# A change to a kernel

A Trainium2 kernel in raw Bass. Each change is traced through the code before it is run; then its result is given, and at the end why.

## The inputs

From the reference program:

~~~python
kernel_name = 'mk_decoder_preln_d1_seqx_r4_3c2e36'
~~~

The reference program's inputs, by name, type and shape:

~~~text
x: float32 [8, 256, 512]
ctx_2048: float32 [8, 256, 512]
mask_BxSx4224_bf0: bool [8, 256, 1056]
L0_attn_w_qkv: float32 [512, 1536]
L0_attn_w_out: float32 [512, 512]
L0_xattn_wq: float32 [512, 512]
L0_xattn_wk: float32 [512, 512]
L0_xattn_wv: float32 [512, 512]
L0_xattn_wo: float32 [512, 512]
L0_ffn_wg: float32 [512, 8]
L0_ffn_W: float32 [8, 512, 512]
L0_ffn_b: float32 [8, 512]
~~~

## The kernel

This version passes the check below. Parts that the changes do not touch are left out, as marked.

~~~python
import math
from contextlib import ExitStack
import concourse.bass as bass
from concourse import mybir
F32 = mybir.dt.float32
F32R = mybir.dt.float32r
BF16 = mybir.dt.bfloat16
F16 = mybir.dt.float16
I32 = mybir.dt.int32
U32 = mybir.dt.uint32
ALU = mybir.AluOpType
ACT = mybir.ActivationFunctionType
AX = mybir.AxisListType
P = 128
B, S, D = 8, 256, 512
DC = D // P
TB = S // P
NT = B * TB
H, HD = 16, 32
HG = P // HD
G = H // HG
E = 8
STAGED = 3
# ... lines 24 to 27 left out
def free_ap(ap, offset, dims):
    return bass.AP(tensor=ap.tensor, offset=ap.offset + offset, ap=[list(ap.ap[0])] + dims)
def wait(engine, semaphore, value):
    if not isinstance(value, int) or value > 0:
        engine.wait_ge(semaphore, value)
def batch_rows(tensor, b):
    rows = tensor[b * S:(b + 1) * S, :] if isinstance(b, int) else tensor[bass.ds(b * S, S), :]
    return rows.rearrange("(t p) n -> p t n", p=P)
def three_pass(pe_matmul, out, lhs, rhs, first=True, last=True, before_low=None):
    (lh, ll), (rh, rl) = lhs, rhs
    steps = [(a, b) for a, b in zip(lh, rh)] + [(a, b) for a, b in zip(lh, rl)] + [(a, b) for a, b in zip(ll, rh)]
    for i, (a, b) in enumerate(steps):
        if before_low and i == len(lh) + len(rl):
# ... lines 41 to 51 stand in the diff
    scale = float(HD) ** -0.5
    LN_UNIT = 15.0 * math.log(2.0)
    NPROB, NPT = HG, 2 * HG
    with ExitStack() as cx:
        sb = lambda n, s, d=F32: cx.enter_context(nc.sbuf_tensor(n, s, d))
        ps = lambda n, s: cx.enter_context(nc.psum_tensor(n, s, F32))
# ... lines 58 to 68 stand in the diff
        nmax, shift = sb("nmax", [P, H, TB]), sb("shift", [P, H, TB])
        prob = sb("prob", [P, NPROB, 3 * P])
        p_part = sb("p_part", [P, NPROB, 2, 3 * P], F16)
        pt = sb("pt", [P, NPT, 2 * 3, P], F16)
# ... lines 73 to 79 stand in the diff
        job_ps = [ps(f"a_job{i}", [P, D]) for i in range(3)]
        s_ps = [ps(f"a_s{i}", [P, TB, S]) for i in range(HG)]
# ... lines 82 to 89 left out
        job_done, job_hi, job_ev = sem("a_job_done"), sem("a_job_hi"), sem("a_job_ev")
# ... lines 91 to 96 left out
        on_done, ot_hi_done, ot_done = sem("on_done"), sem("ot_hi_done"), sem("ot_done")
# ... lines 98 to 123 left out
        def next_piece(i):
            hi, lo = views["qkv"[i // DC]]
            cols = slice(i % DC * P, (i % DC + 1) * P)
            return hi[:, :, cols], lo[:, :, cols], stage[i // DC][:, :, cols]
        def wait_next_split(engine, count):
            wait(engine, next_split[0], (count + 1) // 2)
            wait(engine, next_split[1], count // 2)
        def next_low(engine, i):
            hi, lo, src = next_piece(i)
            engine.wait_ge(next_hi, i + 1)
            engine.tensor_tensor(lo, src, hi.bitcast(F32), ALU.subtract).then_inc(next_split[i % 2], 1)
        def first_ctx(i):
            if i == 0:
                hi, lo = views["kt"]
                return hi[:, :, 0:S], lo[:, :, 0:S], ctx_t_raw
            hi, lo = views["values"]
# ... lines 140 to 201 left out
        def parts_of(j, n):
            b, i = bank(j), int(j[1])
            if crossed(j, n):
                kind, i = crossed(j, n)[0], int(crossed(j, n)[1])
                hi, lo = views[{"q": "qt", "k": "kt", "v": "values"}[kind]]
# ... lines 207 to 213 left out
            hi, lo = q_part if j[0] == "q" else k_part
# ... lines 215 to 217 left out
        def _(sp):
            sp.dma_start(xin[:], batch_rows(x, 0)).then_inc(x0_in, 16)
            chunks = lambda w: w.rearrange("(c p) n -> p c n", p=P)
# ... lines 221 to 236 left out
            def slot(n, h):
# ... lines 238 to 279 left out
        def _(pool):
# ... lines 281 to 291 left out
            def v_lower_parts(j, n):
                i, half, before = int(j[1]), v_half(j), v_at(j, n)
# ... lines 294 to 307 left out
            def value_weights(i, piece):
                hi, lo, src = w_piece(piece)
# ... lines 310 to 313 left out
            def slot(n, h):
# ... lines 315 to 365 left out
        def _(act):
# ... lines 367 to 393 left out
            def slot(n, h):
                e = head_at(h, 0, n)
                if e is not None:
                    g, j = divmod(e, HG)
                    act.wait_ge(shift_done, n * H + h + 1)
                    for q, cols in ((0, slice(0, P)), (1, slice(P, 3 * P))):
                        a = nc.scalar.activation(prob[:, e % NPROB, cols], prob[:, e % NPROB, cols], ACT.Exp, scale=-1.0,
                                                 bias=shift[:, e, q:q + 1], accum_out=rsum[:, g, q, j:j + 1])
# ... lines 402 to 438 left out
        def _(pe):
            def job(j, n):
                b, i = bank(j), int(j[1])
                toks = slice(i * P, (i + 1) * P)
                chunks = range(DC)
# ... lines 444 to 471 left out
                elif j[0] in "uw":
                    hi, lo, _ = w_piece(j[0])
# ... lines 474 to 481 left out
                else:
                    hi, lo, _ = w_piece(j)
# ... lines 484 to 487 left out
            def scores(g, n):
# ... lines 489 to 491 left out
                products = ((0, 0), (0, 1), (1, 0))
                for q in range(TB):
                    for a, z in products:
                        for j in range(HG):
                            rows = slice(j * HD, (j + 1) * HD)
# ... lines 497 to 531 left out
            def slot(n, h):
# ... lines 533 to 550 left out
        def _(dve):
# ... lines 552 to 570 left out
            def split_lo(piece):
                dve.wait_ge(w_split_hi, PIECES.index(piece) + 1)
                hi, lo, src = w_piece(piece)
                nc.vector.tensor_tensor(lo, src, hi.bitcast(F32), ALU.subtract).then_inc(w_split, 1)
            def evac(j, n):
                if j in LATE:
                    dve.wait_ge(job_done, job_at(j, n) + 1)
                    dve.wait_ge(xr_in, 16 * n)
                    rows = xr[:, int(j[1]), :]
# ... lines 580 to 584 left out
                hi, lo, src = parts_of(j, n)
# ... lines 586 to 597 left out
            def slot(n, h):
                s = head_at(h, 0, n)
                if s is not None:
                    dve.wait_ge(s_done, n * H + (s // HG + 1) * HG)
                    wait(dve, p_done, n * H + h - NPROB + 1)
# ... lines 603 to 610 left out
                if t is not None:
                    dve.wait_ge(p_hi_done, n * H + h - LO_LAG + 1)
                    nc.vector.tensor_tensor(p_part[:, t % NPROB, 1, :], prob[:, t % NPROB, :], p_part[:, t % NPROB, 0, :],
                                            ALU.subtract).then_inc(p_done, 1)
# ... lines 615 to 632 left out
                if i is not None:
                    hi, lo, src = first_ctx(i)
                    dve.wait_ge(ctx_hi, i + 1)
                    nc.vector.tensor_tensor(lo, src, hi.bitcast(F32), ALU.subtract).then_inc(ctx_split, 1)
# ... lines 637 to 642 left out
            for h in range(H):
                slot(0, h)
            with dve.Fori(1, B - 2) as n:
                for h in range(H):
                    slot(n, h)
            for n in (B - 2, B - 1, B):
                for h in range(H if n < B else H + LO_JOB_LAG):
                    slot(n, h)
# ... lines 651 to 657 stand in the diff
        self.table = nc.dram_tensor("slots", [self.ROWS, 2], I32).ap()
        self.logits = sb("logits", [P, TB, E])
        self.lmax, self.diff, self.eq = sb("lmax", [P, TB]), sb("diff", [P, TB, E]), sb("eq", [P, TB, E])
        self.ex, self.gsum = sb("ex", [P, TB, E]), sb("gsum", [P, TB])
        self.rank_i, self.rank = sb("rank_i", [P, E], I32), sb("rank", [P, E])
        self.best, self.onehot = sb("best", [P, TB]), sb("onehot", [P, TB, E], BF16)
        self.before, self.ones = sb("before", [P, P], BF16), sb("ones", [P, P], BF16)
        self.next_i, self.next = sb("next_i", [P, E], I32), sb("next", [P, E])
        self.place, self.slot, self.slot_i = sb("place", [P, TB, E]), sb("slot", [P, TB]), sb("slot_i", [P, TB], U32)
        self.entry = sb("entry", [P, TB, 2], I32)
        self.token = sb("token", [P, TB])
        self.ranks_ps = cx.enter_context(nc.psum_tensor("r_ranks", [P, TB + 1, E], F32))
# ... lines 670 to 676 stand in the diff
        nc.gpsimd.memset(self.ones[:], 1.0).then_inc(self.consts, 1)
        nc.gpsimd.iota(self.rank_i[:], pattern=[[-1, E]], base=E, channel_multiplier=0).then_inc(self.consts, 1)
        nc.gpsimd.iota(self.next_i[:], pattern=[[self.SLOTS_OF, E]], base=0, channel_multiplier=0).then_inc(self.consts, 1)
        nc.gpsimd.iota(self.entry[:, :, 0], pattern=[[P, TB]], base=0, channel_multiplier=1).then_inc(self.token_done, 1)
        pool.wait_ge(self.consts, 4)
        pool.wait_ge(self.token_done, 1)
        nc.gpsimd.tensor_copy(self.rank[:], self.rank_i[:]).then_inc(self.consts, 1)
        nc.gpsimd.tensor_copy(self.next[:], self.next_i[:]).then_inc(self.consts, 1)
# ... lines 685 to 687 left out
    def choose(self, nc, dve, n):
        done = n * self.STEPS
        over_e = lambda t: free_ap(t, 0, [[1, TB], [0, E]])
        nc.vector.tensor_reduce(self.lmax[:], self.logits[:], AX.X, ALU.max).then_inc(self.step, 1)
        dve.wait_ge(self.step, done + 1)
        nc.vector.tensor_tensor(self.diff[:], self.logits[:], over_e(self.lmax[:]), ALU.subtract).then_inc(self.diff_done, 1)
        nc.vector.tensor_tensor(self.eq[:], self.logits[:], over_e(self.lmax[:]), ALU.is_equal).then_inc(self.step, 1)
        dve.wait_ge(self.step, done + 2)
        nc.vector.tensor_tensor(self.eq[:], self.eq[:], free_ap(self.rank[:], 0, [[0, TB], [1, E]]), ALU.mult)\
            .then_inc(self.step, 1)
        dve.wait_ge(self.step, done + 3)
        nc.vector.tensor_reduce(self.best[:], self.eq[:], AX.X, ALU.max).then_inc(self.step, 1)
# ... lines 700 to 709 stand in the diff
        act.wait_ge(self.diff_done, n + 1)
        nc.scalar.activation(self.ex[:], self.diff[:], ACT.Exp).then_inc(self.ex_done, 1)
    def count(self, nc, pe, n):
        pe.wait_ge(self.onehot_done, n + 1)
        out, oh = self.ranks_ps, self.onehot
        nc.tensor.matmul(out[:, 0, :], self.before[:], oh[:, 0, :], start=True, stop=True)
        for t in range(TB):
            nc.tensor.matmul(out[:, t + 1, :], self.ones[:], oh[:, 0, :], start=True, stop=False)
            m = nc.tensor.matmul(out[:, t + 1, :], (self.before if t + 1 < TB else self.ones)[:], oh[:, 1, :],
                                 start=False, stop=True)
        m.then_inc(self.ranks_done, 1)
    assert TB == 2
    def place_tokens(self, nc, dve, n):
        done = n * self.STEPS
# ... lines 724 to 735 stand in the diff
        pool.wait_ge(self.slot_done, n + 1)
        pool.sem_inc(tick, 1)
        for t in range(TB):
            pool.indirect_dma_start(self.table, bass.IndirectOffsetOnAxis(ap=self.slot_i[:, t:t + 1], axis=0),
                                    self.entry[:, t, :], None).then_inc(self.entries_in, 16)
    def next_tokens(self, nc, pool, tick, n):
        pool.wait_ge(self.entries_in, (n + 1) * 16 * TB)
        pool.sem_inc(tick, 1)
        nc.gpsimd.tensor_scalar(self.token[:], self.token[:], float(S), None, ALU.add).then_inc(self.consts, 1)
        pool.wait_ge(self.consts, n + self.CONSTS + 1)
        pool.sem_inc(tick, 1)
        nc.gpsimd.tensor_copy(self.entry[:, :, 0], self.token[:]).then_inc(self.token_done, 1)
class Blocks:
    COUNT = NT + E - 1
    AHEAD, LOOK = 4, 3
    RX = 6
# ... lines 752 to 754 left out
    def __init__(self, nc, cx, x2n, stage):
        sb = lambda n, s, d=F32: cx.enter_context(nc.sbuf_tensor("k_" + n, s, d))
        sem = lambda n: cx.enter_context(nc.semaphore("k_" + n))
        self.x2n, self.stage = x2n, stage
        columns = self.COUNT + self.LOOK
        self.upto = sb("upto", [P, E, E])
        self.full_i, self.full = sb("full_i", [P, NT], I32), sb("full", [P, NT])
        self.block_i, self.block_no = sb("block_i", [P, columns], I32), sb("block_no", [P, columns])
        self.first_i, self.first = sb("first_i", [P, E], I32), sb("first", [P, E])
        self.number, self.over = sb("number", [P, E]), sb("over", [P, E, NT])
        self.blocks, self.cum, self.end = sb("blocks", [P, E]), sb("cum", [P, E, E]), sb("end", [P, E])
        self.reach, self.known = sb("reach", [P, 1 + E]), sb("known", [P, E])
        self.skip, self.more, self.base = sb("skip", [P, E - 1]), sb("more", [P, E - 1]), sb("base", [P, self.REST])
        self.past, self.at = sb("past", [P, self.REST, E]), sb("at", [P, self.REST, E - 1])
        self.at_sum, self.owner = sb("at_sum", [P, self.REST]), sb("owner", [P, self.REST])
        self.at_i, self.owner_i = sb("at_i", [P, columns], I32), sb("owner_i", [P, columns], I32)
        self.tab, self.gather_no = sb("tab", [P, columns, 2], I32), sb("gather_no", [P, self.RX, 1], U32)
        self.consts, self.step = sem("consts"), sem("step")
        self.known_done, self.at_done, self.owner_done = sem("known_done"), sem("at_done"), sem("owner_done")
        self.tab_in, self.rows_in = ([sem(f"{n}{i}") for i in range(self.RX)] for n in ("tab_in", "rows_in"))
        self.first_no_done = sem("first_no_done")
        self.steps = 0
# ... lines 777 to 790 left out
    def then(self, dve, instruction):
        self.steps += 1
        instruction.then_inc(self.step, 1)
        dve.wait_ge(self.step, self.steps)
# ... lines 795 to 845 left out
    def entries(self, sp, table, i, k):
# ... lines 847 to 851 left out
        place = self.tab[:, m, :] if isinstance(m, int) else self.tab[:, bass.ds(m, 1), :].rearrange("p o c -> p (o c)")
        sp.dma_start(place, table[bass.ds(row, P), :]).then_inc(self.tab_in[k % self.RX], 16)
    def rows(self, k, columns):
        place, part = divmod(k % self.RX, self.RX // STAGED)
        first_column = part * 2 * D
        return self.stage[place][:].rearrange("p c n -> p (c n)")[:, first_column + columns.start:
                                                                  first_column + columns.stop]
    def gather(self, pool, tick, k, batches):
        pool.sem_inc(tick, 1)
        pool.indirect_dma_start(self.rows(k, slice(0, 2 * D)), None, self.x2n[0:batches * S, :],
                                bass.IndirectOffsetOnAxis(ap=self.gather_no[:, k % self.RX, :], axis=0),
                                bounds_check=batches * S - 1, oob_is_err=False).then_inc(self.rows_in[k % self.RX], 16)
    def first_gather(self, nc, pool, tick, experts, k):
        if k % (self.RX // STAGED) == 0:
            experts.wait_split(pool, experts.last_in(k // (self.RX // STAGED)))
        pool.wait_ge(self.tab_in[k], 16)
        nc.gpsimd.tensor_copy(self.gather_no[:, k, :], self.tab[:, k, 0:1]).then_inc(self.first_no_done, 1)
# ... lines 869 to 910 stand in the diff
    RING = 7
    KEYS = 2 * S
    KC = KEYS // P
    with ExitStack() as cx:
        sb = lambda n, s, d=F32: cx.enter_context(nc.sbuf_tensor("b_" + n, s, d))
        sem = lambda n: cx.enter_context(nc.semaphore("b_" + n))
        wo_raw = bias_sb[:, 0:DC * D].rearrange("p (c n) -> p c n", c=DC)
        views = cross_views(experts)
        wt_hi, wt_lo = ({n: views[n][part] for n in CROSS_PLACES} for part in range(2))
        (kt_hi, kt_lo), (xt_hi, xt_lo), (qt_hi, qt_lo) = views["kt"], views["xt"], views["qt"]
        (v_hi, v_lo), (pt_hi, pt_lo), (ot_hi, ot_lo) = views["values"], views["pt"], views["ot"]
        wg_sb = sb("wg", [P, DC, E])
        flat = stage[CONTEXTS][:].rearrange("p c n -> p (c n)")
        cin = flat[:, 0:TB * D].rearrange("p (t n) -> p t n", t=TB)
        cin_t = flat[:, TB * D:].rearrange("p (c n) -> p c n", c=DC)
# ... lines 926 to 930 left out
        prob = sb("prob", [P, TB, KEYS])
# ... lines 932 to 936 left out
        ring = [cx.enter_context(nc.psum_tensor(f"b_bank{i}", [P, D], F32)) for i in range(RING)]
# ... lines 938 to 944 left out
        job_done, job_hi, job_ev = sem("job_done"), sem("job_hi"), sem("job_ev")
# ... lines 946 to 951 left out
        LAST = "s0 s1 p0 p1 o0 o1 o2 o3 y0 y1 Y0 l0 Y1 l1".split()
# ... lines 953 to 956 left out
        def count(j, n, kind):
            return n * len(kind(ORDER)) + kind(order(n)).index(j)
        done_at = lambda j, n: count(j, n, list) + 1
        ev_at = lambda j, n: count(j, n, ev_jobs) + 1
# ... lines 961 to 965 left out
        def bank(j, n):
            return ring[order(n).index(j) % RING]
        def parts_of(j, n):
            b, i = bank(j, n), int(j[-1])
            toks = slice(i * P, (i + 1) * P)
            chunked = b[:, :].rearrange("p (c n) -> p c n", c=DC)
# ... lines 972 to 975 left out
            return {"X": lambda: (xt_hi[:, :, toks], xt_lo[:, :, toks], chunked),
# ... lines 977 to 979 left out
                    "p": lambda: (pt_hi[:, 2 * i:2 * i + 2, :], pt_lo[:, 2 * i:2 * i + 2, :],
                                  b[:, :].rearrange("p (c n) -> p c n", c=2)),
# ... lines 982 to 993 stand in the diff
            load_ctx_t(1)
            sp.dma_start(wo_raw, chunks(wo)).then_inc(wo_in, 16)
            sp.dma_start(cin, batch_rows(ctx, 1)).then_inc(c_in, 16)
            sp.wait_ge(x1_out, 16 * (B - 1))
            sp.dma_start(xin[:], batch_rows(x1, 2)).then_inc(x_in, 16)
# ... lines 999 to 1008 stand in the diff
                        sp.wait_ge(xn_ready, n * TB)
                        sp.dma_start(xin[:], batch_rows(x1, n + 2)).then_inc(x_in, 16)
# ... lines 1011 to 1014 left out
                sp.wait_ge(job_ev, ev_at("y1", n))
                sp.dma_start(batch_rows(x2n[:, 0:D], n), x2_sb[:]).then_inc(x2_out, 16)
                if more:
                    sp.dma_start(xr[:], batch_rows(x1, n + 1)).then_inc(xr_in, 16)
# ... lines 1019 to 1021 left out
            with sp.Fori(1, B - 2) as n:
# ... lines 1023 to 1040 stand in the diff
        def _(pool):
            nc.gpsimd.memset(expo[:], -0.5).then_inc(consts, 1)
# ... lines 1043 to 1056 left out
            nc.gpsimd.tensor_tensor(wt_lo["o"], wo_raw, wt_hi["o"].bitcast(F32), ALU.subtract).then_inc(wo_split, 1)
# ... lines 1058 to 1066 left out
                routing.next_tokens(nc, pool, tick_pool, n - 1)
            experts.low(nc.gpsimd, 0)
# ... lines 1069 to 1079 stand in the diff
            def rstd_tile(t):
                pool.wait_ge(ln3_dve, (B - 1) * 5 + 3 * (t + 1))
                nc.gpsimd.tensor_tensor(rstd[:, 1, t:t + 1], veps[:, 1, t:t + 1], expo[:, t:t + 1], ALU.pow)\
                    .then_inc(ln3_rstd, 1)
            blocks.first_gather(nc, pool, tick_pool, experts, 0)
            rstd_tile(0)
# ... lines 1086 to 1092 stand in the diff
                act.wait_ge(job_done, done_at(j, n))
                hi, _, src = parts_of(j, n)
                nc.scalar.copy(hi, src).then_inc(job_hi, 1)
            def ctx_hi(k):
                act.wait_ge(c_in, 16 * k)
                nc.scalar.copy(v_hi[:, 0:TB, :], cin).then_inc(c_hi, 1)
            def ctx_t_hi(k):
                act.wait_ge(ct_in, 16 * k)
                nc.scalar.copy(kt_hi[:, :, 0:S], cin_t).then_inc(ct_hi, 1)
            def batch(n):
                for j in order(n):
                    if j[0] == "s":
                        q = int(j[1])
                        act.wait_ge(mx_done, n * TB + q + 1)
                        nc.scalar.activation(prob[:, q, :], bank(j, n)[:, :], ACT.Exp, scale=scale,
                                             bias=nmax[:, q:q + 1], accum_out=rsum[:, q:q + 1]).then_inc(ex_done, 1)
# ... lines 1109 to 1112 left out
                    for e in FREE.get((j, n), ()) if isinstance(n, int) else ():
                        experts.high(nc, act, e)
                    if j == route_after(n) and order(n) is ORDER and has_routing(n):
                        routing.exponentials(nc, act, n - 1)
                    if j == "o3" and order(n) is ORDER:
# ... lines 1118 to 1121 left out
                batch(n)
            batch(B - 2)
# ... lines 1124 to 1130 stand in the diff
            def wait_bank(j, n):
                before = order(n).index(j) - RING
# ... lines 1133 to 1142 left out
                else:
                    pe.wait_ge(job_ev, ev_at(last, of))
            def job(j, n):
# ... lines 1146 to 1148 left out
                rows = slice(i * P, (i + 1) * P)
                chunks = range(DC)
                if j[0] in "XY":
                    if j == "X0":
                        wait(pe, xn_ready, n * TB)
# ... lines 1154 to 1158 left out
                elif j[0] in "qk":
                    if j == "q0":
                        pe.wait_ge(job_ev, ev_at("X1", n))
# ... lines 1162 to 1168 left out
                elif j[0] == "s":
                    if i == 0 and not (isinstance(n, int) and n == 0):
                        pe.wait_ge(job_ev, ev_at("k3", n - 1))
# ... lines 1172 to 1183 left out
                elif j[0] == "o":
                    if i == 0:
                        pe.wait_ge(job_ev, ev_at("p1", n))
                        wait(pe, c_split, n)
# ... lines 1188 to 1191 left out
                elif j[0] == "y":
# ... lines 1193 to 1196 left out
                    hi, lo = (last_ot_hi, last_ot_lo) if order(n) is LAST else (ot_hi, ot_lo)
# ... lines 1198 to 1222 left out
        def _(dve):
# ... lines 1224 to 1243 left out
            def lo_part(j, n):
                dve.wait_ge(job_hi, hi_at(j, n))
                hi, lo, src = parts_of(j, n)
                nc.vector.tensor_tensor(lo, src, hi.bitcast(F32), ALU.subtract).then_inc(job_ev, 1)
# ... lines 1248 to 1262 left out
            def add_output(j, n):
                i = int(j[1])
                if i == 0:
                    dve.wait_ge(xr_in, 16 * (n + 1))
                    wait(dve, x2_out, 16 * n)
                    dve.wait_ge(rinv_done, n + 1)
                dve.wait_ge(job_done, done_at(j, n))
                nc.vector.scalar_tensor_tensor(x2_sb[:, i, :], bank(j, n)[:, :], rinv[:, i:i + 1], xr[:, i, :],
                                               ALU.mult, ALU.add).then_inc(job_ev, 1)
            def move_rows(j, n):
                dve.wait_ge(job_done, done_at(j, n))
                nc.vector.tensor_copy(xt3[:, :, int(j[1]) * P:(int(j[1]) + 1) * P],
                                      bank(j, n)[:, :].rearrange("p (c n) -> p c n", c=DC)).then_inc(job_ev, 1)
            def move_logits(j, n):
                dve.wait_ge(job_done, done_at(j, n))
                nc.vector.tensor_copy(routing.logits[:, int(j[1]), :], bank(j, n)[:, 0:E]).then_inc(job_ev, 1)
            def batch(n):
                of = {"s": scores_max, "y": add_output, "Y": move_rows, "l": move_logits}
                for j in order(n):
                    of.get(j[0], lo_part)(j, n)
                    if j == route_after(n) and has_routing(n):
                        dve.wait_ge(job_ev, ev_at("l1", n - 1))
# ... lines 1285 to 1295 left out
                    if j == "y1":
                        dve.wait_ge(job_ev, ev_at("y1", n))
                        dve.sem_inc(tick, 1)
                        norm_stats(1, n, x2_sb, ln3_dve)
                    if j == "k1":
                        wait(dve, xn3_out, 16 * n)
# ... lines 1302 to 1305 left out
            def tile_stats(t, n):
                first = n * 5 + 3 * t
                dve.wait_ge(job_ev, ev_at(f"y{t}", n))
# ... lines 1309 to 1314 left out
                nc.vector.tensor_scalar(veps[:, 1, t:t + 1], mv[:, 1, t, 1:2], EPS, None, ALU.add).then_inc(ln3_dve, 1)
            def tile_apply(t, n):
                if t == 0:
                    wait(dve, xn3_out, 16 * n)
                dve.wait_ge(ln3_rstd, n + 1 + t)
                nc.vector.tensor_scalar(xn3_sb[:, t, :], x2_sb[:, t, :], mv[:, 1, t, 0:1], rstd[:, 1, t:t + 1],
                                        ALU.subtract, ALU.mult).then_inc(xn3_ready, 1)
            def last_batch(n):
                dve.wait_ge(job_ev, ev_at("l1", n - 1))
                dve.sem_inc(tick, 1)
# ... lines 1325 to 1357 stand in the diff
            dve.wait_ge(routing.consts, Routing.CONSTS)
            with dve.Fori(1, B - 2) as n:
# ... lines 1360 to 1362 left out
            products.dve(dve)
class Products:
    N = B * S
    BLOCKS, AHEAD, LOOK, RX, KNOWN = Blocks.COUNT, Blocks.AHEAD, Blocks.LOOK, Blocks.RX, Blocks.KNOWN
# ... lines 1367 to 1373 left out
    def __init__(self, nc, cx, ident, routing, blocks, experts, x2n_out, bias_sb, bias_in, out):
        sb = lambda n, s, d=F32: cx.enter_context(nc.sbuf_tensor("c_" + n, s, d))
        sem = lambda n: cx.enter_context(nc.semaphore("c_" + n))
        self.nc, self.ident, self.routing, self.blocks, self.experts = nc, ident, routing, blocks, experts
        self.x2n_out, self.bias_sb, self.bias_in, self.out = x2n_out, bias_sb, bias_in, out
        self.xt_hi, self.xt_lo = sb("xt_hi", [P, 2, D], F32R), sb("xt_lo", [P, 2, D], F32R)
        self.scatter_no = sb("scatter_no", [P, self.RX, 1], U32)
        self.out_done = [sem(f"out_done{i}") for i in range(self.RX)]
        self.tick_pool, self.tick_act = sem("tick_pool"), sem("tick_act")
        self.gather_no_done, self.scatter_no_done = sem("gather_no_done"), sem("scatter_no_done")
        self.t_done, self.xt_hi_done, self.xt_done = sem("t_done"), sem("xt_hi_done"), sem("xt_done")
        self.y_done, self.bias_done, self.fin_done = sem("y_done"), sem("bias_done"), sem("fin_done")
    def take(self, banks, y_sb):
        self.t_ps, self.y_ps, self.y_sb = banks[0:2], banks[2:4], y_sb
# ... lines 1388 to 1395 left out
    def sync(self, sp):
        routing, blocks = self.routing, self.blocks
        BLOCKS, LOOK, RX, KNOWN = self.BLOCKS, self.LOOK, self.RX, self.KNOWN
# ... lines 1399 to 1406 left out
    def pool(self, pool):
        nc, routing, blocks, experts = self.nc, self.routing, self.blocks, self.experts
        BLOCKS, AHEAD, RX, KNOWN, BEHIND, YB, N = self.BLOCKS, self.AHEAD, self.RX, self.KNOWN, self.BEHIND, self.YB, self.N
# ... lines 1410 to 1416 left out
        def gather(i, k):
            m = number_of(i, k)
            if isinstance(i, int) and k % (RX // STAGED) == 0:
                experts.wait_split(pool, experts.last_in(k // (RX // STAGED)))
# ... lines 1421 to 1434 left out
        def step(i, k):
# ... lines 1436 to 1444 left out
    def act(self, act):
        nc, routing, blocks = self.nc, self.routing, self.blocks
        BLOCKS, AHEAD, LOOK, RX = self.BLOCKS, self.AHEAD, self.LOOK, self.RX
# ... lines 1448 to 1452 left out
        def gather_numbers(i, k):
            act.wait_ge(tab_in[k % RX], (turn(i, k) + 1) * 16)
            act.sem_inc(tick_act, 1)
            nc.scalar.copy(gather_no[:, k % RX, :], column(tab, i, k, 0)).then_inc(gather_no_done, 1)
        def scatter_numbers(i, k):
            nc.scalar.copy(scatter_no[:, k % RX, :], column(tab, i, k, 0)).then_inc(scatter_no_done, 1)
        def step(i, k):
            m = number_of(i, k)
            act.wait_ge(t_done, m + 1)
            nc.scalar.copy(xt_hi[:, k % 2, :], t_ps[k % 2][:, :]).then_inc(xt_hi_done, 1)
# ... lines 1463 to 1468 left out
    def pe(self, pe):
        nc, ident, routing, blocks, experts = self.nc, self.ident, self.routing, self.blocks, self.experts
        BLOCKS, RX, KNOWN = self.BLOCKS, self.RX, self.KNOWN
        number_of, turn, rows, rows_in, owner_i = blocks.number_of, blocks.turn, blocks.rows, blocks.rows_in, blocks.owner_i
# ... lines 1473 to 1475 left out
        def transposes(i, k):
# ... lines 1477 to 1480 left out
            for c in range(DC):
                t = nc.tensor.transpose(t_ps[k % 2][:, c * P:(c + 1) * P],
                                        rows(k, slice(D + c * P, D + (c + 1) * P)), ident[:])
            t.then_inc(t_done, 1)
        def product(i, k):
            m = number_of(i, k)
            if k == KNOWN:
                pe.wait_ge(blocks.owner_done, 1)
# ... lines 1489 to 1494 stand in the diff
                           ([xt_hi[:, k % 2, c * P:(c + 1) * P] for c in range(DC)],
                            [xt_lo[:, k % 2, c * P:(c + 1) * P] for c in range(DC)]),
                           ([wt_hi[:, c, bass.ds(e * D, D)] for c in range(DC)],
                            [wt_lo[:, c, bass.ds(e * D, D)] for c in range(DC)]))
            y.then_inc(y_done, 1)
        def step(i, k):
# ... lines 1501 to 1508 stand in the diff
        product(0, BLOCKS - 1)
    def dve(self, dve):
        nc, routing, blocks, experts = self.nc, self.routing, self.blocks, self.experts
        BLOCKS, RX, KNOWN, YB = self.BLOCKS, self.RX, self.KNOWN, self.YB
        number_of, turn, rows, owner_i = blocks.number_of, blocks.turn, blocks.rows, blocks.owner_i
        column, tab, bias_sb, bias_in, out_done = self.column, blocks.tab, self.bias_sb, self.bias_in, self.out_done
# ... lines 1515 to 1520 stand in the diff
                dve.wait_ge(blocks.owner_done, 1)
            e = dve.value_load(owner_i[0:1, bass.ds(m, 1)] if not isinstance(m, int) else owner_i[0:1, m:m + 1],
                               min_val=0, max_val=E - 1)
# ... lines 1524 to 1530 stand in the diff
            dve.wait_ge(bias_done, m + 1)
            gate = column(tab, i, k, 1).bitcast(F32)
            nc.vector.scalar_tensor_tensor(y_sb[k % YB], y_sb[k % YB], gate, rows(k, slice(0, D)),
                                           ALU.mult, ALU.add).then_inc(fin_done, 1)
        def step(i, k):
            m = number_of(i, k)
# ... lines 1537 to 1542 stand in the diff
                finish(i, k - 1)
        self.blocks_loop(dve, step)
        finish(0, BLOCKS - 1)
def program(nc, x, ctx, ctx_t, w_qkv, w_out, wq, wk, wv, wo, wg, w, bias, out):
    with ExitStack() as cx:
        ident = cx.enter_context(nc.sbuf_tensor("ident", [P, P], F32))
        x1 = nc.dram_tensor("x1", [B * S, D], F32).ap()
        x2n = nc.dram_tensor("x2n", [B * S, 2 * D], F32).ap()
        stage_tensor = lambda i: cx.enter_context(nc.sbuf_tensor(f"stage{i}", [P, DC, D], F32))
        stage = [stage_tensor(i) for i in range(STAGED)]
        sem = lambda n: cx.enter_context(nc.semaphore(n))
        x1_out, x1_last_out, x2n_out = sem("x1_out"), sem("x1_last_out"), (sem("x2_out"), sem("xn3_out"))
# ... lines 1555 to 1561 stand in the diff
        blocks = Blocks(nc, cx, x2n, stage)
        bias_sb, bias_in = cx.enter_context(nc.sbuf_tensor("bias_sb", [P, E * D], F32)), sem("bias_in")
        experts.add_stages(bias_sb)
        x2_sb, xn3_sb = rows_tensor("x2_sb"), rows_tensor("xn3_sb")
        products = Products(nc, cx, ident, routing, blocks, experts, x2n_out, bias_sb, bias_in, out)
        cross_attention(nc, ident, routing, blocks, products, x1, x1_out, x1_last_out, ctx, ctx_t, wo, wg,
                        x2n, x2n_out, xin, xr, xn, x2_sb, xn3_sb, bias, bias_sb, bias_in, stage, w, experts)
def kernel(x, ctx_2048, mask_BxSx4224_bf0, L0_attn_w_qkv, L0_attn_w_out, L0_xattn_wq, L0_xattn_wk, L0_xattn_wv,
# ... lines 1570 to 1573 left out
    rows = lambda t: np.ascontiguousarray(np.asarray(t).reshape(B * S, D))
# ... lines 1575 to 1587 left out
~~~

## The check

Each version is built for the chip and then run in the instruction-level simulator with its race detector on. The run must end, and the outputs must be finite and agree with the reference within bounds. A version can fail by a data race, a semaphore race, a deadlock, NaN or inf, wrong values, a read of memory that it has not written, or a refusal by the build. The simulator fills memory that was never written with NaN and refuses most reads of bytes that still belong to an earlier tile. The race detector takes semaphore waits and drains, with what follows from them, as order. Queue order serves between TensorE's matmuls and transposes, except in the row-tile case below; on another engine it does not order a compute instruction's write after an earlier compute instruction's read, whatever the distance. It also counts as data races, when nothing orders them, two engines on one PSUM bank and 32-partition quadrant, reads included; two matmuls from different row tiles of one tiling mode into one bank and quadrant; and two Pool instructions in which different Q7 cores both read or both write the same 16 partitions, the cores being counted from each operand's start partition. A wait on an engine's compute instruction covers its earlier compute instructions. Most reads of SBUF or PSUM bytes last written under another tensor's name are refused, padding included.

## Change 1, to the kernel above

~~~diff
--- before.py
+++ after.py
@@ -41,11 +41,11 @@
             before_low()
         ins = pe_matmul(out, a, b, start=first and i == 0, stop=last and i == len(steps) - 1)
     return ins
-CROSS_PLACES = {"q": 0, "k": 1, "v": 2, "o": 6}
+CROSS_PLACES = {"q": 0, "k": 1, "v": 2, "o": 7}
 def cross_views(experts):
     views = {n: experts.place(e) for n, e in CROSS_PLACES.items()}
     views.update(kt=experts.place(3), xt=experts.place(4, 0, S), qt=experts.place(4, S, D), values=experts.place(5),
-                 pt=experts.place(7, 0, S), ot=experts.place(7, S, D))
+                 pt=experts.place(6, 0, S), ot=experts.place(6, S, D))
     return views
 def self_attention(nc, ident, x, w_qkv, w_out, x1, xin, xr, xn, x1_out, x1_last_out, stage, stage_in, next_weights,
                    ctx, ctx_t, experts):
@@ -58,11 +58,11 @@
         sem = lambda n: cx.enter_context(nc.semaphore(n))
         views = cross_views(experts)
         w_hi, w_lo = zip(*(experts.place(e) for e in (3, 2, 5)))
-        wo_hi, wo_lo = experts.place(7)
+        wo_hi, wo_lo = experts.place(6)
         stats, mv = sb("a_stats", [P, TB, 6]), sb("a_mv", [P, TB, 2])
         veps, rstd, expo = sb("a_veps", [P, TB]), sb("a_rstd", [P, TB]), sb("a_expo", [P, TB])
         xt_hi, xt_lo = views["xt"]
-        q_part, k_part = experts.place(4, S, D), experts.place(6, 0, S)
+        q_part, k_part = experts.place(4, S, D), experts.place(7, 0, S)
         v_part = [sb(f"v_part{i}", [P, TB, D], BF16) for i in range(3)]
         v_rest = sb("v_rest", [P, 2 * TB, D // 2])
         mask = sb("mask", [P, 2 * P])
@@ -73,7 +73,7 @@
         rsum, rinv = sb("rsum", [P, G, TB, HG]), sb("rinv", [P, G, TB, HG])
         rinv_wide = [sb(f"rinv_wide{i}", [P, TB, HG, HD]) for i in range(2)]
         o_sb = [sb(f"a_o_sb{i}", [P, S]) for i in range(2)]
-        ot_hi, ot_lo = experts.place(6, S, D)
+        ot_hi, ot_lo = experts.place(7, S, D)
         raw = [stage[i][:] for i in (0, 1, 2, 0)]
         ctx_raw = stage[0][:, 2:4, :]
         ctx_t_raw = stage[0][:, 0:2, :].rearrange("p a n -> p (a n)").rearrange("p (c s) -> p c s", c=DC)
@@ -651,7 +651,7 @@
 class Routing:
     SLOTS_OF = B * S
     ROWS = E * SLOTS_OF + (E + 3) * P
-    STEPS = 9
+    STEPS = 8
     def __init__(self, nc, cx):
         sb = lambda n, s, d=F32: cx.enter_context(nc.sbuf_tensor("r_" + n, s, d))
         sem = lambda n: cx.enter_context(nc.semaphore("r_" + n))
@@ -670,7 +670,7 @@
         self.consts, self.token_done, self.entries_in = sem("consts"), sem("token_done"), sem("entries_in")
         self.step, self.diff_done, self.ex_done = sem("step"), sem("diff_done"), sem("ex_done")
         self.onehot_done, self.gate_done = sem("onehot_done"), sem("gate_done")
-        self.ranks_done, self.slot_done = sem("ranks_done"), sem("slot_done")
+        self.ranks_done, self.slot_done, self.gsum_done = sem("ranks_done"), sem("slot_done"), sem("gsum_done")
     CONSTS = 8
     def constants(self, nc, pool):
         nc.gpsimd.memset(self.before[:], 1.0).then_inc(self.consts, 1)
@@ -700,10 +700,9 @@
         dve.wait_ge(self.step, done + 4)
         nc.vector.tensor_tensor(self.onehot[:], self.eq[:], over_e(self.best[:]), ALU.is_equal).then_inc(self.onehot_done, 1)
     def gates(self, nc, dve, n):
-        done = n * self.STEPS
         dve.wait_ge(self.ex_done, n + 1)
-        nc.vector.tensor_reduce(self.gsum[:], self.ex[:], AX.X, ALU.add).then_inc(self.step, 1)
-        dve.wait_ge(self.step, done + 5)
+        nc.vector.tensor_reduce(self.gsum[:], self.ex[:], AX.X, ALU.add).then_inc(self.gsum_done, 1)
+        dve.wait_ge(self.gsum_done, n + 1)
         dve.wait_ge(self.token_done, n + 1)
         nc.vector.reciprocal(self.entry[:, :, 1].bitcast(F32), self.gsum[:]).then_inc(self.gate_done, 1)
     def exponentials(self, nc, act, n):
@@ -724,12 +723,13 @@
         dve.wait_ge(self.ranks_done, n + 1)
         nc.vector.tensor_tensor(self.place[:], self.ranks_ps[:, 0:TB, :], free_ap(self.next[:], 0, [[0, TB], [1, E]]),
                                 ALU.add).then_inc(self.step, 1)
-        dve.wait_ge(self.step, done + 6)
+        dve.wait_ge(self.step, done + 5)
         nc.vector.tensor_tensor(self.place[:], self.place[:], self.onehot[:], ALU.mult).then_inc(self.step, 1)
         nc.vector.tensor_tensor(self.next[:], self.next[:], self.ranks_ps[:, TB, :], ALU.add).then_inc(self.step, 1)
+        dve.wait_ge(self.step, done + 7)
+        nc.vector.tensor_reduce(self.slot[:], self.place[:], AX.X, ALU.add).then_inc(self.step, 1)
         dve.wait_ge(self.step, done + 8)
-        nc.vector.tensor_reduce(self.slot[:], self.place[:], AX.X, ALU.add).then_inc(self.step, 1)
-        dve.wait_ge(self.step, done + 9)
+        dve.wait_ge(self.token_done, n + 1)
         nc.vector.tensor_copy(self.slot_i[:], self.slot[:]).then_inc(self.slot_done, 1)
     def store_entries(self, nc, pool, tick, n):
         pool.wait_ge(self.gate_done, n + 1)
@@ -869,42 +869,49 @@
         pool.wait_ge(self.first_no_done, k + 1)
         self.gather(pool, tick, k, B - 1)
 class ExpertWeights:
-    BUFFER = (0, 1, 4, 3, 2, 0, 2, 1)
-    HIGH_ORDER = (0, 1, 2, 4, 3, 5, 7, 6)
-    def __init__(self, nc, cx, stage):
+    BUFFER = (0, 1, 0, 1, 2, 3, 4, 2)
+    def __init__(self, nc, cx, stage, xin, xn):
         sb = lambda n: cx.enter_context(nc.sbuf_tensor(n, [P, DC, E * D], F32R))
         sem = lambda n: cx.enter_context(nc.semaphore("e_" + n))
-        self.hi, self.lo, self.stage = sb("w_hi"), sb("w_lo"), [t[:] for t in stage]
-        self.hi_done = sem("hi_done")
+        self.hi, self.lo = sb("w_hi"), sb("w_lo")
+        self.stage, self.rows = [[t[:]] for t in stage], [xin[:], xn[:]]
+        self.hi_done, self.split = sem("hi_done"), sem("split")
         self.loaded = [sem(f"in{i}") for i in range(max(self.BUFFER) + 1)]
-        self.split = [sem(f"split{i}") for i in range(max(self.BUFFER) + 1)]
     def add_stages(self, bias_sb):
-        self.stage += [bias_sb[:, i * DC * D:(i + 1) * DC * D].rearrange("p (c n) -> p c n", c=DC) for i in range(2)]
+        self.stage += [[bias_sb[:, 0:DC * D].rearrange("p (c n) -> p c n", c=DC)], self.rows]
     def place(self, e, start=0, stop=D):
         return [t[:, :, e * D + start:e * D + stop] for t in (self.hi, self.lo)]
     def earlier(self, e):
-        return self.BUFFER[:e].count(self.BUFFER[e])
+        return [i for i in range(e) if self.BUFFER[i] == self.BUFFER[e]]
+    def parts(self, e):
+        parts = self.stage[self.BUFFER[e]]
+        size = DC // len(parts)
+        return [(part, slice(i * size, (i + 1) * size)) for i, part in enumerate(parts)]
     def load(self, sp, w, e):
-        b = self.BUFFER[e]
-        wait(sp, self.split[b], self.earlier(e) * DC)
-        sp.dma_start(self.stage[b], w[e].rearrange("(c p) n -> p c n", p=P)).then_inc(self.loaded[b], 16)
+        if self.earlier(e):
+            self.wait_split(sp, self.earlier(e)[-1])
+        for part, chunks in self.parts(e):
+            sp.dma_start(part, w[e][chunks.start * P:chunks.stop * P, :].rearrange("(c p) n -> p c n", p=P))\
+                .then_inc(self.loaded[self.BUFFER[e]], 16)
     def high(self, nc, act, e):
-        act.wait_ge(self.loaded[self.BUFFER[e]], 16 * (self.earlier(e) + 1))
-        nc.scalar.copy(self.place(e)[0], self.stage[self.BUFFER[e]]).then_inc(self.hi_done, 1)
+        loads = sum(len(self.parts(i)) for i in self.earlier(e) + [e])
+        act.wait_ge(self.loaded[self.BUFFER[e]], 16 * loads)
+        for part, chunks in self.parts(e):
+            m = nc.scalar.copy(self.place(e)[0][:, chunks, :], part)
+        m.then_inc(self.hi_done, 1)
     def low(self, engine, e, pieces=range(DC)):
         hi, lo = self.place(e)
-        b = self.BUFFER[e]
-        engine.wait_ge(self.hi_done, self.HIGH_ORDER.index(e) + 1)
+        engine.wait_ge(self.hi_done, e + 1)
+        if e and pieces[0] == 0:
+            self.wait_split(engine, e - 1)
         for c in pieces:
-            engine.tensor_tensor(lo[:, c, :], self.stage[b][:, c, :], hi[:, c, :].bitcast(F32), ALU.subtract)\
-                .then_inc(self.split[b], 1)
+            part, chunks = next(p for p in self.parts(e) if c in range(p[1].start, p[1].stop))
+            engine.tensor_tensor(lo[:, c, :], part[:, c - chunks.start, :], hi[:, c, :].bitcast(F32), ALU.subtract)\
+                .then_inc(self.split, 1)
     def wait_split(self, engine, e):
-        engine.wait_ge(self.split[self.BUFFER[e]], DC * (self.earlier(e) + 1))
+        engine.wait_ge(self.split, e * DC + DC)
     def last_in(self, b):
         return max(e for e in range(E) if self.BUFFER[e] == b)
-    def all_split(self, engine):
-        for b in range(len(self.split)):
-            self.wait_split(engine, self.last_in(b))
 def cross_attention(nc, ident, routing, blocks, products, x1, x1_out, x1_last_out, ctx, ctx_t, wo, wg,
                     x2n, x2n_out, xin, xr, xn, x2_sb, xn3_sb, bias, bias_sb, bias_in, stage, w, experts):
     scale = float(D) ** -0.5
@@ -982,12 +989,17 @@
                     "o": lambda: (ot_hi[:, i, :], ot_lo[:, i, :], b[:, 0:S])}[j[0]]()
         last_ot_hi, last_ot_lo = ((t[:].rearrange("p k n -> p (k n)")).rearrange("p (c n) -> p c n", c=DC)
                                   for t in (products.xt_hi, products.xt_lo))
-        products.take(ring, (xin[:, 0, :], xin[:, 1, :], xn[:, 0, :]))
+        products.take(ring, (xr[:, 0, :], xr[:, 1, :], prob[:, 0, :]))
         block = cx.enter_context(nc.Block())
         @block.sync
         def _(sp):
             chunks = lambda t: t.rearrange("(c p) n -> p c n", p=P)
             channels = lambda b: ctx_t[b * D:(b + 1) * D, :] if isinstance(b, int) else ctx_t[bass.ds(b * D, D), :]
+            half = E * D // 2
+            def load_bias(i):
+                sp.dma_start(bias_sb[:, i * half:(i + 1) * half],
+                             bass.AP(tensor=bias.tensor, offset=bias.offset + i * half, ap=[[0, P], [1, half]]))\
+                    .then_inc(bias_in, 16)
             load_ctx_t = lambda b: sp.dma_start(cin_t, chunks(channels(b))).then_inc(ct_in, 16)
             sp.wait_ge(unused_done, 2)
             sp.dma_start(routing.table.rearrange("(p k) c -> p k c", p=P), unused).then_inc(init_in, 16)
@@ -999,10 +1011,11 @@
             sp.wait_ge(x1_last_out, 16)
             sp.dma_start(xr[:], batch_rows(x1, 0)).then_inc(xr_in, 16)
             sp.dma_start(wg_sb[:], chunks(wg)).then_inc(wg_in, 16)
-            for e in (0, 1, 2):
+            for e in (0, 1):
                 experts.load(sp, w, e)
             sp.wait_ge(wo_split, 2)
-            experts.load(sp, w, 3)
+            experts.load(sp, w, 5)
+            load_bias(1)
             def batch(n, more, load):
                 if load:
                     if not (isinstance(n, int) and n == 0):
@@ -1023,18 +1036,19 @@
                 batch(n, True, True)
             sp.wait_ge(ct_split, B - 1)
             sp.wait_ge(c_split, B - 1)
-            experts.load(sp, w, 4)
+            for e in (4, 2):
+                experts.load(sp, w, e)
+            sp.wait_ge(job_ev, ev_at("X1", B - 2))
+            experts.load(sp, w, 6)
             batch(B - 2, True, False)
-            for e in (5, 7, 6):
+            for e in (3, 7):
                 experts.load(sp, w, e)
             sp.wait_ge(blocks.known_done, 2)
             sp.wait_ge(routing.entries_in, 16 * TB * (B - 1))
             for k in range(Blocks.KNOWN):
                 blocks.entries(sp, routing.table, 0, k)
-            for e in (2, 3):
-                experts.wait_split(sp, e)
-            sp.dma_start(bias_sb[:], bass.AP(tensor=bias.tensor, offset=bias.offset, ap=[[0, P], [1, E * D]]))\
-                .then_inc(bias_in, 16)
+            experts.wait_split(sp, 5)
+            load_bias(0)
             batch(B - 1, False, False)
             products.sync(sp)
         @block.gpsimd
@@ -1069,11 +1083,9 @@
             rstd_ln3(B - 2)
             routing.store_entries(nc, pool, tick_pool, B - 3)
             experts.low(nc.gpsimd, 1)
+            experts.low(nc.gpsimd, 2)
             routing.next_tokens(nc, pool, tick_pool, B - 3)
-            experts.low(nc.gpsimd, 2)
             routing.store_entries(nc, pool, tick_pool, B - 2)
-            for e in (4, 3):
-                experts.low(nc.gpsimd, e)
             routing.next_tokens(nc, pool, tick_pool, B - 2)
             for stored in x2n_out:
                 pool.wait_ge(stored, 16 * (B - 1))
@@ -1086,7 +1098,7 @@
             blocks.first_gather(nc, pool, tick_pool, experts, 1)
             rstd_tile(1)
             products.pool(pool)
-        FREE = {("q3", B - 2): (0,), ("k3", B - 2): (1,), ("v1", B - 2): (2,), ("p1", B - 1): (4, 3), ("o3", B - 1): (5, 7)}
+        FREE = {("q3", B - 2): (0,), ("k3", B - 2): (1,), ("v1", B - 2): (2,), ("p1", B - 1): (3, 4), ("o3", B - 1): (5, 6)}
         @block.scalar
         def _(act):
             def hi_part(j, n):
@@ -1124,7 +1136,7 @@
             routing.exponentials(nc, act, B - 2)
             batch(B - 1)
             act.wait_ge(job_done, done_at("y1", B - 1))
-            experts.high(nc, act, 6)
+            experts.high(nc, act, 7)
             products.act(act)
         @block.tensor
         def _(pe):
@@ -1325,33 +1337,37 @@
                 routing.choose(nc, dve, n - 1)
                 scores_max("s0", n)
                 scores_max("s1", n)
-                routing.gates(nc, dve, n - 1)
                 lo_part("p0", n)
                 lo_part("p1", n)
                 routing.place_tokens(nc, dve, n - 1)
+                routing.gates(nc, dve, n - 1)
                 nc.vector.reciprocal(rinv[:], rsum[:]).then_inc(rinv_done, 1)
+                lo_part("o0", n)
+                experts.low(nc.vector, 3, (0, 1))
+                lo_part("o1", n)
+                experts.low(nc.vector, 3, (2, 3))
+                lo_part("o2", n)
+                experts.low(nc.vector, 4, (0, 1))
+                lo_part("o3", n)
                 blocks.known_blocks(nc, dve, routing)
-                for j in ("o0", "o1", "o2", "o3"):
-                    lo_part(j, n)
-                experts.low(nc.vector, 5)
                 add_output("y0", n)
                 tile_stats(0, n)
-                experts.low(nc.vector, 7, (0, 1))
-                tile_apply(0, n)
+                experts.low(nc.vector, 4, (2, 3))
                 add_output("y1", n)
                 tile_stats(1, n)
+                tile_apply(0, n)
+                experts.low(nc.vector, 5, (0,))
+                tile_apply(1, n)
                 move_rows("Y0", n)
-                tile_apply(1, n)
-                experts.low(nc.vector, 7, (2,))
+                experts.low(nc.vector, 5, (1,))
                 move_logits("l0", n)
                 move_rows("Y1", n)
-                experts.low(nc.vector, 7, (3,))
-                experts.low(nc.vector, 6, (0,))
+                experts.low(nc.vector, 5, (2, 3))
                 move_logits("l1", n)
                 dve.wait_ge(job_ev, ev_at("l1", n))
                 dve.sem_inc(tick, 1)
                 routing.choose(nc, dve, n)
-                experts.low(nc.vector, 6, (1, 2, 3))
+                experts.low(nc.vector, 6, (0, 1))
                 routing.gates(nc, dve, n)
                 routing.place_tokens(nc, dve, n)
             batch(0)
@@ -1489,6 +1505,7 @@
             e = pe.value_load(owner_i[0:1, bass.ds(m, 1)] if not isinstance(m, int) else owner_i[0:1, m:m + 1],
                               min_val=0, max_val=E - 1)
             pe.wait_ge(xt_done, m + 1)
+            pe.wait_ge(experts.split, e * DC + DC)
             if k >= 2:
                 pe.wait_ge(bias_done, m - 1)
             y = three_pass(nc.tensor.matmul, y_ps[k % 2][:, :],
@@ -1501,8 +1518,6 @@
             transposes(i, k)
             if isinstance(i, int) and k == 0:
                 routing.count(nc, pe, B - 1)
-            if isinstance(i, int) and k == 1:
-                experts.all_split(pe)
             if k >= 1:
                 product(i, k - 1)
         self.blocks_loop(pe, step)
@@ -1515,6 +1530,7 @@
         t_ps, y_ps, y_sb, xt_hi, xt_lo = self.t_ps, self.y_ps, self.y_sb, self.xt_hi, self.xt_lo
         xt_hi_done, xt_done, y_done, bias_done, fin_done = (self.xt_hi_done, self.xt_done, self.y_done, self.bias_done,
                                                             self.fin_done)
+        LOWS = {0: (6, (2, 3)), 2: (7, (0, 1)), 3: (7, (2, 3))}
         def finish(i, k):
             m = number_of(i, k)
             if k == KNOWN:
@@ -1524,7 +1540,7 @@
             if k >= YB:
                 dve.wait_ge(out_done[(k - YB) % RX], (turn(i, k - YB) + 1) * 16)
             if isinstance(i, int) and k == 0:
-                dve.wait_ge(bias_in, 16)
+                dve.wait_ge(bias_in, 32)
             dve.wait_ge(y_done, m + 1)
             nc.vector.tensor_tensor(y_sb[k % YB], y_ps[k % 2][:, :], bias_sb[:, bass.ds(e * D, D)], ALU.add)\
                 .then_inc(bias_done, 1)
@@ -1537,6 +1553,8 @@
             dve.wait_ge(xt_hi_done, m + 1)
             nc.vector.tensor_tensor(xt_lo[:, k % 2, :], t_ps[k % 2][:, :], xt_hi[:, k % 2, :].bitcast(F32),
                                     ALU.subtract).then_inc(xt_done, 1)
+            if isinstance(i, int) and k in LOWS:
+                experts.low(nc.vector, *LOWS[k])
             if isinstance(i, int) and k == 1:
                 blocks.other_blocks(nc, dve, routing)
             if k >= 1:
@@ -1555,7 +1573,7 @@
         rows_tensor = lambda n: cx.enter_context(nc.sbuf_tensor(n, [P, TB, D], F32))
         xin, xr, xn = rows_tensor("xin"), rows_tensor("xr"), rows_tensor("xn")
         stage_in = [sem(f"stage_in{i}") for i in range(STAGED)]
-        experts = ExpertWeights(nc, cx, stage)
+        experts = ExpertWeights(nc, cx, stage, xin, xn)
         self_attention(nc, ident, x, w_qkv, w_out, x1, xin, xr, xn, x1_out, x1_last_out, stage, stage_in, (wq, wk, wv),
                        ctx, ctx_t, experts)
         routing = Routing(nc, cx)
~~~

### Trace

1. The hunks in order.
 - `CROSS_PLACES`, `cross_views`, `self_attention`: expert places 6 and 7 change roles. Cross `o` weights go to 7 and `pt`/`ot` to 6; self `wo` goes to 6 and `k_part`/`ot` to 7.
 - `Routing`: `STEPS` 9 to 8, new `gsum_done`, `place_tokens` renumbered with an added `token_done` wait.
 - `ExpertWeights`: new `BUFFER`, one `split` semaphore, expert 6 staged in `xin`+`xn`, highs in order 0 to 7.
 - `take`: `y_sb` becomes `xr` (two rows) and `prob[:, 0, :]`.
 - sync: reordered loads, bias in two halves.
 - Pool: lows 0, 1, 2 only. ACT: `FREE` and the final `high`.
 - DVE `last_batch`: lows 3 to 6, `gates` after `place_tokens`, `known_blocks` later.
 - Products: PE waits on `split` per expert; `LOWS`; `bias_in` 32.

2. Places. Do two live values share a place? Self `wo` (6) is apart from `k_part`, `ot` (7), as they were before with the numbers exchanged. Cross `wo` (7) is apart from `pt`/`ot` (6). The renaming is uniform in every printed use. It holds.

3. Routing counts. `choose` increments `step` for `lmax`, `eq`, `eq*rank`, `best`: 4. `place_tokens` adds 1 (wait 5), then 2 (wait 7), then 1 (wait 8). The total is 8 = `STEPS`. For n=0 the waits are 5, 7, 8; for n=7 they are 61, 63, 64. `gsum` counts n+1 on its own semaphore, so `gates` may stand before or after. Could `slot_i` be overwritten while the preceding indirect DMA reads it, now that `gates` comes later? `dve.wait_ge(self.token_done, n + 1)` now precedes the copy. For n>0 that increment comes from `next_tokens(n-1)`, after its `entries_in` wait. Closed.

4. `split`. Can increments from Pool and DVE mix? Pool gives 4, 8, 12. DVE's `low(3,(0,1))` has `pieces[0] == 0`, so it waits `split` >= 12. Experts 4, 5, 6, 7 start at 16, 20, 24, 28 and end at 32. The later calls (2,3), (1,), and (2,3) of 6 stay on DVE. Each value therefore names one set of finished pieces, with no mixing.

5. Highs. `low` waits `hi_done >= e + 1`. ACT issues 0 (q3), 1 (k3), 2 (v1), then 3, 4 (p1), 5, 6 (o3), 7 after `y1`. The order matches the index. Are the places dead? Places 3 and 4 (`kt`, `qt`) are read by the s jobs, which precede p1. Places 5 and 6 (`values`, `pt`) are read through o3. The LAST order uses `last_ot_hi`, so `ot` in place 6 is not read by y. Place 7 feeds y0 and y1, and `act.wait_ge(job_done, done_at("y1", B - 1))` precedes its high. The low halves follow through `hi_done`. Sound.

6. Staging. Buffers: e0, e2 in stage 0; e1, e3 in stage 1; e4, e7 in stage 2; e5 in the first bias half; e6 in `xin`+`xn`. `load(2)` waits `split` 4, `load(3)` waits 8, `load(7)` waits 20. High waits: e2 32, e3 32, e4 16, e7 32, e6 32 (two DMAs, full sum), e5 16. Both halves of 6 have shape [P, 2, D], chunks 0:2 and 2:4, so `c - chunks.start` stays in 0..1.

7. Is `xin`/`xn` free for `load(6)`? `sp.wait_ge(job_ev, ev_at("X1", B - 2))` comes first. The X jobs at B-2 take the last normalised rows: the last printed x1 load with `load` true is at B-3, for rows B-1. X1's evacuation follows the PE read of `xn`, which follows the read of `xin`. The norm lines themselves are left out; the absence of a further x load agrees. Products no longer put `y_sb` there.

8. `y_sb`. `xr` is last read by `add_output("y1")`, on DVE itself, with later DVE waits between it and the first bias add. `prob[:, 0, :]` is [P, 512] = D wide, read by the p jobs and, as part of `xt3`, by the l jobs, whose completion DVE awaited in `move_logits`. DVE writes each row before the second operation and the scatter read it.

9. Bias. `half` = 2048 = DC*D, so half 1 shares nothing with `wo_raw` or expert 5. Half 0 is loaded after `wait_split(sp, 5)` (24). The reader waits for 32, the full sum of both; the Trainium skill's DMA page says only a full count shows landing, and no intermediate value is used. Closed.

10. Deadlock around B-2. SP waits at `load(2)` for Pool's `low(0)`, which needs ACT's high 0 at q3. Does q3 need SP's later `batch(B - 2)`? `xr` for B-2 and the x1 rows were sent in earlier batches, so no. ACT's high 2 at v1 then needs `load(2)`, already issued before the X1 wait. Pool's `low(2)` precedes `next_tokens(B - 3)`; the DVE users of that token are in the last batch. No cycle.

11. Deadlock in the last batch. SP's `load(7)` needs split 20, from DVE `low(4,(2,3))` before y1. Pool's `first_gather(0)` needs `tab_in[0]`, which SP sends after `load(7)`, and only then `rstd_tile(0)` runs. DVE's `tile_apply(0)` stands after `low(4,(2,3))`, so the chain goes one way. `known_blocks` also precedes it. SP then waits for 24, from `low(5,(2,3))` after Y1; nothing before it on DVE needs SP's last batch. ACT's high 7 waits for `load(7)`. Acyclic.

12. Products. LOWS: step 0 finishes expert 6 (28), step 2 gives 30, step 3 gives 32. PE's `product(k)` waits 4e+4. Can it stall DVE? `finish(0)` runs in step 1 with `split` 28, and `finish(1)` in step 2 with 30. Blocks 0 and 1 therefore need owners up to 6; `finish(2)` runs after 32. Only a draw leaving experts 0 to 6 with almost no full blocks gives block 0 or 1 to expert 7; with eight experts over 2048 rows, early blocks belong to low experts. Gather 4 on Pool needs `last_in(2)` = 7, so 32, reached in DVE step 3, which needs rows 0 to 3 only. `YB` is 3, so finishes 0 to 2 need no scatter. The exact Pool order is left out. The tail is `finish(0, BLOCKS - 1)` alone, with i=0 and large k, and does not use `LOWS`.

13. PE reads of weights: was `all_split` guarding anything else? The per-expert wait covers lows 0 through e, hence the highs too. Gathers into the stages keep `wait_split(last_in)`: 12, 16, 32.

14. Weighing. No fault follows from the printed lines. The riskiest new access is the expert 6 load into `xin` and `xn`, closed by the X1 wait. The remaining risk is a stall between gather 4 and the hidden Pool steps, or an unlucky owner of block 0 or 1. The forecast is a pass.

Verdict before the run: it passes the check (chance of passing: 82 in 100).

### Result

The version passed the check.

## Why change 1 passed

A near version failed with a data race:

~~~text
RaceCondition: Single-core race (core 0)
WRITE(w_lo) without proper synchronization with prior op READ(w_lo) which is PE instruction #698, but this WRITE is only synchronized with PE instructions through #640.
Prior Instruction I-2726 :  PE Matmult out=[dt.float32@a_job1_set:[[512, 128], [1, 512]]] in=[dt.float32r@w_lo_set+15360:[[16384, 128], [1, 512]], dt.float32r@w_hi_set+15616:[[16384, 128], [1, 128]]] start_tensor_calc=False stop_tensor_calc=False tile_size=(128, 128) tile_position=(0, 0) 
[cut]
~~~

From that version to this one (the hunks that bear on the fault; 4 others are left out):

~~~diff
--- before.py
+++ after.py
@@ -74,5 +74,5 @@
         rinv_wide = [sb(f"rinv_wide{i}", [P, TB, HG, HD]) for i in range(2)]
         o_sb = [sb(f"a_o_sb{i}", [P, S]) for i in range(2)]
-        ot_hi, ot_lo = experts.place(6, S, D)
+        ot_hi, ot_lo = experts.place(7, S, D)
         raw = [stage[i][:] for i in (0, 1, 2, 0)]
         ctx_raw = stage[0][:, 2:4, :]
~~~

The change exchanges the roles of places 6 and 7. The self-attention output weights move to place 6 by `wo_hi, wo_lo = experts.place(6)`. The version holds because the attention output moves too: `ot_hi, ot_lo = experts.place(7, S, D)`. In `self_attention` it shares place 7 only with `k_part`, which takes columns 0 to 255, while `ot` takes 256 to 511.

The near version kept `ot` at `experts.place(6, S, D)`. In its message, `w_lo_set+15360` is 3 × 4096 + 6 × 512: chunk 3 of place 6, all 512 columns, which is `wo_lo`. `w_hi_set+15616` is 256 further, with 128 columns: `ot_hi` in place 6. One matmul thus takes weights and activations from the same place. The unsynchronised write is cut from the message; it is likely a later `ot_lo` write landing on `wo_lo` columns that PE #698 still reads, since its wait covers PE only through #640.

The deciding rule comes from the code and the message: two live values may not share bytes. The near version differs in four more hunks that are not shown, but the message concerns `w_lo` alone. On a chip the overlap would also overwrite weights (not run).

The trace in hindsight. The forecast was right. Step 2 decided it: it sets `wo` in 6 apart from `k_part` and `ot` in 7, exactly the pair the near version got wrong, though it does not spell out the column halves. Recounted: `step` 4 + 4 = 8, `split` 12 to 32, stage ends 12, 16, 32, bias half 2048.

Steps 7 and 12 rested on left-out lines: the normalisation, the Pool order in Products and the block owners. The result settles that nothing stalls for these inputs. It does not settle a draw that gives block 0 or 1 to expert 7, where `product` would wait for 32 while DVE waits in `finish` (not run).

To carry over. When a change exchanges the places of buffers that live in one shared tensor, list every user of each place with its column range and lifetime, and check that each moved. A race message's offset, split into chunk, place and column, shows which user stayed behind.
